# A change to a kernel

A Trainium2 kernel in Tile. Each change is traced through the code before it is run; then its result is given, and at the end why.

## The inputs

From the reference program:

~~~python
kernel_name = 'mk_conv_preact_d2_conv_nchw256_38b39b'
~~~

The reference program's inputs, by name, type and shape:

~~~text
x: float32 [8, 256, 64, 64]
L0_conv_w_qkv: float32 [768, 256]
L0_conv_w_kg: float32 [36, 192]
L0_conv_b_kg: float32 [36]
L0_conv_alpha: float32 []
L0_conv_beta: float32 []
L0_conv_w_proj: float32 [256, 256]
L1_conv_w_off: float32 [27, 256, 3, 3]
L1_conv_b_off: float32 [27]
L1_conv_w: float32 [256, 256, 3, 3]
~~~

## The kernel

This version passes the check below.

~~~python
from contextlib import ExitStack
import numpy as np
import concourse.bass as bass
import concourse.tile as tile
from concourse import mybir
from concourse._compat import with_exitstack
F32 = mybir.dt.float32
I32 = mybir.dt.int32
AF = mybir.ActivationFunctionType
ALU = mybir.AluOpType
AX = mybir.AxisListType
PSUM = bass.MemoryType.PSUM
DRAM = bass.MemoryType.DRAM
P = 128
C = 256
NT = C // P
H = W = 64
L = H * W
WP = W + 2
R = 8
N = R * W
NB = N // P
NC = H // R
KK = 9
HEADS = 4
NOM = 27
ENTRIES = (H + 2) * WP + 1
ES = 2 * C
T = 8
KT = T + 2
NK = KT * KT
TC = W // T
NH = 2
GROUP = 8
EPS = 1e-5
SLOTS = NC * KK
BLOCKS = SLOTS * NB
SUM_AHEAD = 6
SCALE_AHEAD = SUM_AHEAD + 2
GATHERS = 10
LEAD = SUM_AHEAD + GATHERS
STEPS = 2 * SLOTS
STEPS_AHEAD = 12
STEPS_FIRST = 7 + 1
@with_exitstack
def preact_kernel(ctx: ExitStack, tc: tile.TileContext, a: dict, out: bass.AP):
    nc = tc.nc
    x = a["x"]
    B = x.shape[0]
    const = ctx.enter_context(tc.tile_pool(name="const", bufs=1))
    dram = ctx.enter_context(tc.tile_pool(name="dram", bufs=1, space=DRAM))
    image = const.tile([P, NT, L], F32, tag="x", name="x")
    kept = [dram.tile([P, NT, L], F32, tag=f"x1{i}", name=f"x1{i}") for i in range(2)]
    sources = x.rearrange("b (t p) l -> b p t l", p=P)
    def load_chunk(b, c, queue=nc.sync):
        s = slice(c * N, (c + 1) * N)
        queue.dma_start(image[:, :, s], sources[b][:, :, s])
    def const_tile(name, shape, queue=nc.scalar):
        t = const.tile(shape, F32, tag=name, name=name)
        queue.dma_start(t, a[name])
        return t
    for c in (0, 2, 4, 6, 7):
        load_chunk(0, c)
    gp = ctx.enter_context(tc.tile_pool(name="gp", bufs=GATHERS))
    w_qkv = [gp.tile([96, 4, C], F32, tag="g", name=f"w_qkv{i}") for i in range(2)]
    for i in range(2):
        nc.scalar.dma_start(w_qkv[i], a["w_qkv"][:, 4 * i : 4 * i + 4, :])
    w_kgT = gp.tile([96, 8, KK], F32, tag="g", name="w_kgT")
    nc.scalar.dma_start(w_kgT, a["w_kgT"])
    for c in (1, 3, 5):
        load_chunk(0, c, nc.scalar)
    alpha = const_tile("alpha", [P, 1])
    gmat = const_tile("gmat", [P, P])
    bkg = const_tile("bkg", [P, 1])
    w_qkvT = const_tile("w_qkvT", [P, NT, 3 * C])
    ident = const_tile("ident", [P, P])
    near_k = const_tile("near_k", [P, NK])
    spread = const_tile("spread", [P, NK], nc.sync)
    near = const_tile("near", [NK, T * T], nc.sync)
    turn_y = const_tile("turn_y", [P, 3, KK], nc.sync)
    turn_x = const_tile("turn_x", [P, 3, 3], nc.sync)
    beta = const_tile("beta", [P, 1], nc.sync)
    w_projT = const_tile("w_projT", [P, NT, C], nc.sync)
    w_off = const_tile("w_off", [P, NT, KK, 32], nc.sync)
    b_off = const_tile("b_off", [P, 1], nc.sync)
    base = const_tile("base", [P, NC * NB, 2 * KK], nc.sync)
    eps = const.tile([P, 1], F32, tag="eps", name="eps")
    nc.vector.memset(eps, EPS)
    one = const.tile([P, 1], F32, name="one")
    nc.vector.memset(one, 1.0)
    wts2 = []
    for i in range(2):
        t = const.tile([P, NB, HEADS, 32], F32, tag=f"wts{i}", name=f"wts{i}")
        nc.vector.memset(t, 0.0)
        wts2.append(t)
    xns = [const.tile([P, NT, R + 2, WP], F32, tag=f"xn{i}", name=f"xn{i}") for i in range(3)]
    for t in xns:
        nc.gpsimd.memset(t, 0.0)
    kt = const.tile([P, NT, R + 2, WP], F32, tag="k", name="k")
    vt = const.tile([P, NT, TC, KT, KT], F32, tag="v", name="v")
    nc.gpsimd.memset(kt, 0.0)
    nc.gpsimd.memset(vt, 0.0)
    w_effT = const.tile([P, NT, P // 2], F32, tag="w_effT", name="w_effT")
    nc.vector.memset(w_effT, 0.0)
    zero = gp.tile([P, 2 * ES], F32, tag="g", name="zero")
    nc.vector.memset(zero, 0.0)
    tables = []
    for i in range(min(2, B)):
        t = dram.tile([ENTRIES, ES], F32, tag=f"table{i}", name=f"table{i}")
        tables.append(t)
        nc.sync.dma_start(t[:WP], zero[:WP, :ES])
        nc.sync.dma_start(
            t[WP - 1 : WP - 1 + H * WP].rearrange("(r x) e -> r (x e)", x=WP)[:, : 2 * ES],
            zero[:H],
        )
        for o in range(H * WP, ENTRIES, P):
            n = min(P, ENTRIES - o)
            nc.sync.dma_start(t[o : o + n], zero[:n, :ES])
    w_conv = const_tile("w_conv", [P, NT, KK, C], nc.sync)
    p1 = ctx.enter_context(tc.tile_pool(name="p1", bufs=1))
    p2 = ctx.enter_context(tc.tile_pool(name="p2", bufs=2))
    wp = ctx.enter_context(tc.tile_pool(name="wp", bufs=4))
    ps_a = ctx.enter_context(tc.tile_pool(name="ps_a", bufs=4, space=PSUM))
    ps_t = ctx.enter_context(tc.tile_pool(name="ps_t", bufs=2, space=PSUM))
    ps_o = ctx.enter_context(tc.tile_pool(name="ps_o", bufs=NT, space=PSUM))
    def psum_a(name):
        return ps_a.tile([P, 512], F32, tag="a", name=name)
    class Norm:
        def __init__(self, stats, name):
            self.name = name
            self.mv = mv = p1.tile([P, NT, 2], F32, tag="mv", name=f"mv_{name}")
            for ct in range(NT):
                nc.vector.bn_aggr(mv[:, ct, :], stats[:, ct].rearrange("p c s -> p (c s)"))
        def means(self):
            mv, name = self.mv, self.name
            ps = psum_a(f"gn_{name}")
            nc.tensor.matmul(ps[:, 0:NT], gmat, mv[:, :, 0], start=True, stop=True)
            self.gn = gn = p2.tile([P, 3, NT], F32, tag="gn", name=f"gn_{name}")
            nc.vector.tensor_copy(gn[:, 0, :], ps[:, 0:NT])
            self.d = d = p1.tile([P, NT], F32, tag="gnd", name=f"gnd_{name}")
            nc.vector.tensor_sub(d, mv[:, :, 0], gn[:, 0, :])
            nc.vector.tensor_mul(d, d, d)
            nc.vector.tensor_add(d, d, mv[:, :, 1])
        def ready(self):
            gn, name = self.gn, self.name
            ps = psum_a(f"gv_{name}")
            nc.tensor.matmul(ps[:, 0:NT], gmat, self.d, start=True, stop=True)
            std = p1.tile([P, NT], F32, tag="gns", name=f"gns_{name}")
            nc.scalar.activation(std, ps[:, 0:NT], AF.Sqrt, bias=eps)
            nc.vector.reciprocal(gn[:, 1, :], std)
            nc.vector.scalar_tensor_tensor(
                gn[:, 2, :], gn[:, 0, :], -1.0, gn[:, 1, :], ALU.mult, ALU.mult
            )
            return gn
    def folded():
        ps = psum_a("eff")[:, : NT * HEADS * KK].rearrange(
            "p (c h k) -> p c h k", c=NT, h=HEADS
        )
        for ct in range(NT):
            for h in range(HEADS):
                for i in range(2):
                    nc.tensor.matmul(
                        ps[:, ct, h, :],
                        w_qkv[h // 2][:, 2 * (h % 2) + i, ct * P : (ct + 1) * P],
                        w_kgT[:, 2 * h + i, :],
                        start=(i == 0),
                        stop=(i == 1),
                    )
        return ps
    def fold(ps):
        for ct in range(NT):
            nc.vector.tensor_scalar(
                w_effT[:, ct, 0 : HEADS * KK],
                ps[:, ct].rearrange("p h k -> p (h k)"),
                alpha,
                None,
                ALU.mult,
            )
        nc.vector.tensor_scalar(bkg, bkg, alpha, None, ALU.mult)
    def normed(xt, gn, c, at, above=None, cts=range(NT)):
        xn = xns[at]
        lo, hi = max(0, R * c - 1), min(H, R * c + R + 1)
        if above is not None:
            kept = 2 if c + 1 < NC else 1
            lo += kept
            nc.vector.tensor_scalar(
                xn[:, :, 0:kept, 1 : W + 1],
                xns[above][:, :, R : R + kept, 1 : W + 1],
                one,
                None,
                ALU.mult,
            )
        if c == 0 and 0 in cts:
            nc.vector.memset(xn[:, :, 0, :], 0.0)
        if c == NC - 1 and 0 in cts:
            nc.vector.memset(xn[:, :, R + 1, :], 0.0)
        even = lo + (hi - lo) // 2 * 2
        for a, b in [(lo, even)] + [(even, hi)] * (even < hi):
            o = a - (R * c - 1)
            for ct in cts:
                nc.vector.tensor_scalar(
                    xn[:, ct, o : o + b - a, 1 : W + 1],
                    xt[:, ct, a * W : b * W].rearrange("p (r w) -> p r w", w=W),
                    gn[:, 0, ct : ct + 1],
                    gn[:, 1, ct : ct + 1],
                    ALU.subtract,
                    ALU.mult,
                )
        return xn
    def strided(t, step, n, offset, size):
        ap = [list(d) for d in t.ap]
        return bass.AP(
            tensor=t.tensor, offset=t.offset + offset, ap=[ap[0], [step, n], *ap[1:-1], [1, size]]
        )
    def window(t, ct, k):
        dy, dx = divmod(k, 3)
        if ct is None:
            return t[:, :, dy : dy + R, dx : dx + W]
        return t[:, ct, dy : dy + R, dx : dx + W]
    stats0: dict = {}
    norm0: dict = {}
    def first_stats(b, c):
        if c == 0:
            stats0[b] = p2.tile([P, NT, NC, 6], F32, tag="stats0", name=f"stats0_{b}")
        for ct in range(NT):
            nc.vector.bn_stats(
                stats0[b][:, ct, c, :], image[:, ct, c * N : (c + 1) * N]
            )
        if c == NC - 1:
            norm0[b] = Norm(stats0[b], f"0_{b}")
    class Attention:
        G = NB * HEADS
        def __init__(self, b, c, xn, stats):
            self.c, self.u, self.xn, self.stats = c, f"{b}_{c}", xn, stats
            self.xt, self.b = image, b
        def q(self, m):
            if m == 0:
                self.qt = p1.tile([P, NT, N], F32, tag="q", name=f"q_{self.u}")
            ps = psum_a(f"psq_{self.u}_{m}")
            for ct in range(NT):
                nc.tensor.matmul(
                    ps,
                    w_qkvT[:, ct, m * P : (m + 1) * P],
                    window(self.xn, ct, 4),
                    start=(ct == 0),
                    stop=(ct == NT - 1),
                )
            nc.scalar.copy(
                self.qt[:, m].rearrange("p (t y x) -> p y t x", y=T, x=T),
                ps.rearrange("p (y t x) -> p y t x", y=T, x=T),
            )
        def carry_k(self):
            if self.c + 1 < NC:
                nc.scalar.copy(kt[:, :, 0:2, :], kt[:, :, R : R + 2, :])
        def carry_v(self):
            if self.c + 1 < NC:
                nc.scalar.copy(
                    vt[:, :, :, 0:2, :].rearrange("p c t y x -> p (c t) (y x)"),
                    vt[:, :, :, R : R + 2, :].rearrange("p c t y x -> p (c t) (y x)"),
                )
        def keyed(self, which, m, to):
            for lo, hi in [(0, 2)] * (self.c == 0) + [(2, R + 2)]:
                ps = psum_a(f"ps{'qkv'[which]}_{self.u}_{lo}_{m}")
                o = which * C + m * P
                for ct in range(NT):
                    nc.tensor.matmul(
                        ps[:, : (hi - lo) * W],
                        w_qkvT[:, ct, o : o + P],
                        self.xn[:, ct, lo:hi, 1 : W + 1],
                        start=(ct == 0),
                        stop=(ct == NT - 1),
                    )
                to(lo, hi, ps[:, : (hi - lo) * W].rearrange("p (r w) -> p r w", w=W))
        def k(self, m):
            self.keyed(
                1, m, lambda lo, hi, ps: nc.scalar.copy(kt[:, m, lo:hi, 1 : W + 1], ps)
            )
        def v(self, m):
            def to(lo, hi, ps):
                nc.scalar.copy(
                    vt[:, m, 1 : TC - 1, lo:hi, :], strided(ps, T, TC - 2, T - 1, KT)
                )
                nc.scalar.copy(
                    strided(vt[:, m, 0, lo:hi, :], (TC - 1) * NK - 1, 2, 1, KT - 1),
                    strided(ps, W - KT + 1, 2, 0, KT - 1),
                )
            self.keyed(2, m, to)
        def products(self, jj):
            if jj == 0:
                self.qk = p1.tile([P, NB, NT, 2, NK], F32, tag="qk", name=f"qk_{self.u}")
            qk = self.qk
            self.both = both = [psum_a(f"qk_{self.u}_{jj}_{h}") for h in range(2)]
            for ct in range(NT):
                for j in range(2):
                    for t in range(2):
                        o = 2 * (2 * jj + j) + t
                        for h in range(2):
                            r = slice(64 * h, 64 * h + 64)
                            n = (2 * j + ct) * NK
                            nc.tensor.matmul(
                                both[h][64 * t : 64 * t + 64, n : n + NK],
                                self.qt[r, ct, o * T * T : (o + 1) * T * T],
                                kt[r, ct, :, T * o : T * o + KT],
                                start=True,
                                stop=True,
                            )
            o = 4 * (jj + 1) * T * T
            holds[:] = [self.qt[:, NT - 1, o - 1 : o]]
        def masked(self, jj):
            for h in range(2):
                nc.vector.tensor_mul(
                    self.qk[:, 2 * jj : 2 * jj + 2, :, h, :],
                    self.both[h][:, : 4 * NK].rearrange("p (j c k) -> p j c k", j=2, c=NT),
                    near_k.unsqueeze(1).unsqueeze(1).to_broadcast([P, 2, NT, NK]),
                )
        def logits_1(self):
            G = self.G
            qk = self.qk.rearrange("p j c h (y x) -> p (j c h y) x", x=KT)
            by = p1.tile([P, G * KT, 3], F32, tag="tw", name=f"by_{self.u}")
            nc.vector.tensor_reduce(
                by, qk[:, :, 0:9].rearrange("p g (a x) -> p g x a", x=3), AX.X, ALU.add
            )
            nc.vector.tensor_add(by[:, :, 0], by[:, :, 0], qk[:, :, 9])
            self.by = by.rearrange("p (g y) x -> p g (y x)", y=KT)
        def logits_2(self):
            G, by = self.G, self.by
            self.lt = lt = p1.tile([P, G, KK], F32, tag="lt", name=f"lt_{self.u}")
            nc.vector.tensor_reduce(
                lt, by[:, :, 0:27].rearrange("p g (a k) -> p g k a", k=KK), AX.X, ALU.add
            )
            nc.vector.tensor_add(lt[:, :, 0:3], lt[:, :, 0:3], by[:, :, 27:30])
        def generated(self):
            ps = psum_a(f"gen_{self.u}")
            for ct in range(NT):
                nc.tensor.matmul(
                    ps[64 * ct : 64 * ct + 64, :],
                    w_effT[:, ct],
                    window(self.xn, ct, 4),
                    start=True,
                    stop=True,
                )
            self.gs = gs = p1.tile([P, N], F32, tag="gs", name=f"gs_{self.u}")
            nc.scalar.activation(
                gs.rearrange("p (t y x) -> p y t x", y=T, x=T),
                ps.rearrange("p (y t x) -> p y t x", y=T, x=T),
                AF.Identity,
                bias=bkg,
            )
        def turned(self):
            ps = psum_a(f"gt_{self.u}")
            for j in range(NB):
                nc.tensor.transpose(
                    ps[:, j * P : (j + 1) * P], self.gs[:, j * P : (j + 1) * P], ident
                )
            self.gt = ps
        def summed(self):
            ps, n = self.gt, HEADS * KK
            self.kb = kb = p1.tile([P, self.G, KK], F32, tag="kb", name=f"kb_{self.u}")
            nc.vector.tensor_reduce(
                kb.rearrange("p (j h) k -> p j (h k)", j=NB),
                ps.rearrange("p (j c k) -> p j k c", j=NB, c=NT)[:, :, 0:n],
                AX.X,
                ALU.add,
            )
        def softmax_1(self):
            G, u, lt = self.G, self.u, self.lt
            mx = p1.tile([P, G], F32, tag="mx", name=f"mx_{u}")
            nc.vector.tensor_reduce(mx, lt, AX.X, ALU.max)
            nc.vector.tensor_sub(lt, lt, mx.unsqueeze(2).to_broadcast([P, G, KK]))
            nc.scalar.activation(lt, lt, AF.Exp)
        def softmax_2(self):
            G, e = self.G, self.lt
            sm = p1.tile([P, G], F32, tag="sm", name=f"sm_{self.u}")
            nc.vector.tensor_reduce(sm, e, AX.X, ALU.add)
            nc.vector.reciprocal(sm, sm)
            nc.vector.tensor_mul(e, e, sm.unsqueeze(2).to_broadcast([P, G, KK]))
        def twisted(self):
            G, kb, u = self.G, self.kb, self.u
            tw = p1.tile([P, G, 3, KK], F32, tag="tw", name=f"tw_{u}")
            nc.vector.tensor_mul(
                tw,
                kb.unsqueeze(2).to_broadcast([P, G, 3, KK]),
                turn_y.unsqueeze(1).to_broadcast([P, G, 3, KK]),
            )
            nc.vector.tensor_reduce(
                kb.rearrange("p g (a x) -> p g a x", a=3),
                tw.rearrange("p g a (y x) -> p g a x y", y=3),
                AX.X,
                ALU.add,
            )
            tw = p1.tile([P, G * 3, 3, 3], F32, tag="tw", name=f"tx_{u}")
            nc.vector.tensor_mul(
                tw,
                kb.rearrange("p g (a x) -> p (g a) x", a=3)
                .unsqueeze(2)
                .to_broadcast([P, G * 3, 3, 3]),
                turn_x.unsqueeze(1).to_broadcast([P, G * 3, 3, 3]),
            )
            nc.vector.tensor_reduce(
                kb.rearrange("p g (a c) -> p (g a) c", c=3), tw, AX.X, ALU.add
            )
        def softmax_3(self):
            nc.vector.scalar_tensor_tensor(
                wts2[self.c % 2].rearrange("p j h k -> p (j h) k")[:, :, 0:KK],
                self.lt,
                beta,
                self.kb,
                ALU.mult,
                ALU.add,
            )
        def weights(self):
            ps = psum_a(f"w_{self.u}")
            for j in range(NB):
                nc.tensor.transpose(
                    ps[:, j * P : (j + 1) * P],
                    wts2[self.c % 2][:, j].rearrange("p h k -> p (h k)"),
                    ident,
                )
            self.wsb = p1.tile([P, N], F32, tag="gs", name=f"wsb_{self.u}")
            nc.scalar.copy(self.wsb, ps)
        def spread_weights(self):
            self.wk = []
            for h in range(HEADS):
                ps = psum_a(f"wk_{self.u}_{h}")
                nc.tensor.matmul(
                    ps[:NK],
                    spread[32 * h : 32 * h + KK],
                    self.wsb[32 * h : 32 * h + KK],
                    start=True,
                    stop=True,
                )
                wk = p2.tile([NK, N], F32, tag="wk", name=f"wk_{self.u}_{h}", bufs=HEADS)
                nc.vector.tensor_mul(
                    wk.rearrange("p (t n) -> p t n", n=T * T),
                    ps[:NK].rearrange("p (t n) -> p t n", n=T * T),
                    near.unsqueeze(1).to_broadcast([NK, TC, T * T]),
                )
                self.wk.append(wk)
        def keys(self, i):
            self.vk = p1.tile([NK, TC // NH, C], F32, tag="vk", name=f"vk_{self.u}_{i}")
            for j in range(TC // NH // 2):
                ps = psum_a(f"vk_{self.u}_{i}_{j}")
                for t in range(2):
                    o = TC // NH * i + 2 * j + t
                    for ct in range(NT):
                        nc.tensor.transpose(
                            ps[:NK, t * C + ct * P : t * C + (ct + 1) * P],
                            vt[:, ct, o].rearrange("p y x -> p (y x)"),
                            ident,
                        )
                nc.scalar.copy(
                    self.vk[:, 2 * j : 2 * j + 2, :].rearrange("p t c -> p (t c)"), ps[:NK]
                )
        def weighted(self, i):
            n = N // NH
            if i == 0:
                self.acc = p1.tile([P, NT, N], F32, tag="q", name=f"acc_{self.u}")
            av = psum_a(f"av_{self.u}_{i}").rearrange("p (m n) -> p m n", m=NT)
            for g in range(2):
                for t in range(TC // NH):
                    for h in range(2):
                        o = 64 * (2 * g + h)
                        nc.tensor.matmul(
                            av[64 * h : 64 * h + 64, g, t * T * T : (t + 1) * T * T],
                            self.vk[:, t, o : o + 64],
                            self.wk[2 * g + h][:, i * n + t * T * T : i * n + (t + 1) * T * T],
                            start=True,
                            stop=True,
                        )
            nc.scalar.copy(self.acc[:, :, i * n : (i + 1) * n], av)
            holds[:] = [self.vk[:, TC // NH - 1, C - 1 : C]]
        def project(self, m):
            ps = psum_a(f"proj_{self.u}_{m}")
            for ct in range(NT):
                nc.tensor.matmul(
                    ps,
                    w_projT[:, ct, m * P : (m + 1) * P],
                    self.acc[:, ct].rearrange("p (t y x) -> p y t x", y=T, x=T),
                    start=(ct == 0),
                    stop=(ct == NT - 1),
                )
            return ps
        def add(self, m, ps):
            x1 = self.xt[:, m, self.c * N : (self.c + 1) * N]
            nc.vector.tensor_add(x1, ps, x1)
        def second_stats(self):
            for ct in range(NT):
                nc.vector.bn_stats(
                    self.stats[:, ct, self.c, :],
                    self.xt[:, ct, self.c * N : (self.c + 1) * N],
                )
            if self.b + 1 == B:
                return
            s = slice(self.c * N, (self.c + 1) * N)
            nc.sync.dma_start(kept[self.b % 2][:, :, s], self.xt[:, :, s])
    def attention(b):
        xt = image
        first, only = b == 0, b + 1 == B
        jobs, due[:] = due[:], []
        gn = norm0[b]
        gn.means()
        for job in jobs[:1]:
            job()
        stats = p2.tile([P, NT, NC, 6], F32, tag="stats", name=f"stats1_{b}")
        yield None
        gn = gn.ready()
        yield None
        xn = normed(xt, gn, 0, 2)
        for job in jobs[1:2]:
            job()
        yield None
        d = added = None
        for c in range(NC):
            if c != 1:
                a_ = Attention(b, c, xn, stats)
                a_.q(0)
                if c == 0:
                    for job in jobs[2:3]:
                        job()
                if added:
                    added.second_stats()
                if c in (2, 4, 5, 6, 7) or only and c > 2:
                    yield None
                    if c == 2:
                        for job in jobs[4:5]:
                            job()
                a_.q(1)
                yield None if c in (0, 2) else "quiet"
            else:
                a_ = follows
            ahead_of = c + 1 < NC
            at = 2 * (c % 2)
            a_.k(0)
            if ahead_of:
                xn = normed(xt, gn, c + 1, at, cts=(0,))
            yield None if ahead_of else "quiet"
            a_.k(1)
            if ahead_of:
                normed(xt, gn, c + 1, at, cts=(1,))
            yield None if ahead_of else "quiet"
            if d and not first:
                d.keys(0)
            a_.products(0)
            if c == 0:
                for job in jobs[3:4]:
                    job()
            yield None if c == 0 else "quiet"
            a_.generated()
            a_.masked(0)
            yield None
            a_.products(1)
            a_.turned()
            yield "quiet"
            if d:
                d.weighted(0)
            else:
                a_.v(0)
            a_.masked(1)
            a_.summed()
            yield None
            a_.logits_1()
            a_.carry_k()
            if d:
                d.keys(1)
                d.carry_v()
                yield None
                a_.v(0)
                a_.logits_2()
                a_.softmax_1()
                yield None
                d.weighted(1)
                a_.twisted()
            else:
                a_.v(1)
                a_.logits_2()
                yield None
                a_.softmax_1()
                a_.twisted()
                follows = Attention(b, 1, xn, stats)
                follows.q(0)
            yield None
            if d:
                a_.v(1)
            else:
                follows.q(1)
            a_.softmax_2()
            a_.softmax_3()
            yield None
            if d:
                d.add(0, d.project(0))
                yield None
            a_.weights()
            if only and c == 2:
                yield "quiet"
            if d:
                d.add(1, d.project(1))
                added = d
            yield None
            a_.spread_weights()
            if first:
                a_.keys(0)
            yield None
            d = a_
        if not first:
            d.keys(0)
        added.second_stats()
        yield None
        d.weighted(0)
        yield "quiet"
        d.keys(1)
        yield "quiet"
        d.weighted(1)
        yield "quiet"
        if not first:
            later[0]()
        yield "quiet"
        d.add(0, d.project(0))
        d.add(1, d.project(1))
        d.second_stats()
        gn = Norm(stats, f"1_{b}")
        yield None
        if not first:
            later[1]()
        yield "quiet"
        gn.means()
        yield None
        gn.ready()
        yield gn.gn
    def prepare(b, gn):
        xt = image
        entries = tables[b % 2][: (H + 2) * WP].rearrange("(r x) e -> r x e", x=WP)
        zs: dict = {}
        def flat(c):
            zs[c] = []
            for ct in range(NT):
                z = p2.tile([P, N], F32, tag="wk", name=f"z_{b}_{c}_{ct}", bufs=HEADS)
                nc.scalar.activation(
                    z.rearrange("p (i h w) -> p h i w", h=2, w=W),
                    xt[:, ct, c * N : (c + 1) * N].rearrange("p (h i w) -> p h i w", h=2, w=W),
                    AF.Identity,
                    scale=gn[:, 1, ct : ct + 1],
                    bias=gn[:, 2, ct : ct + 1],
                )
                zs[c].append(z)
        def to_table(c):
            z = zs.pop(c)
            tag = ("qk", "vk", "q")[c % 3]
            ts = p1.tile([P, R // 2, C], F32, tag=tag, name=f"ts_{b}_{c}")
            for i in range(0, R // 2, 2):
                ps = psum_a(f"ptab_{b}_{c}_{i}").rearrange("p (j e) -> p j e", j=2)
                for j in range(2):
                    for ct in range(NT):
                        nc.tensor.transpose(
                            ps[:, j, ct * P : (ct + 1) * P],
                            z[ct][:, (i + j) * P : (i + j + 1) * P],
                            ident,
                        )
                nc.scalar.copy(ts[:, i : i + 2, :], ps)
            y = R * c
            for h in range(2):
                t = ts[W * h : W * h + W]
                ap = [list(d) for d in t.ap]
                pairs = bass.AP(
                    tensor=t.tensor, offset=t.offset, ap=[ap[0], [C, R // 2 - 1], [1, 2 * C]]
                )
                o = y + 1 + R // 2 * h
                nc.sync.dma_start(
                    entries[o : o + R // 2 - 1, 1 : W + 1].rearrange("r x e -> x r e"), pairs
                )
            for r, e, i in [(y + R // 2, 0, R // 2 - 1), (y, C, 0)]:
                for h in range(2):
                    nc.sync.dma_start(
                        entries[r + R // 2 * h, 1 : W + 1, e : e + C],
                        ts[W * h : W * h + W, i, :],
                    )
        class Offsets:
            def __init__(self, c, xn):
                self.c, self.xn = c, xn
            def part(self, lo, hi):
                if lo == 0:
                    self.ps = psum_a(f"om_{b}_{self.c}")
                for n in range(lo, hi):
                    k, ct = divmod(n, NT)
                    tail = n - (KK * NT - 2)
                    for half in range(1 if tail < 0 else 2):
                        g = n % 4 if tail < 0 else tail + 2 * half
                        cols, ys = slice(0, N), slice(0, R)
                        if tail >= 0:
                            cols = slice(half * N // 2, (half + 1) * N // 2)
                            ys = slice(half * R // 2, (half + 1) * R // 2)
                        nc.tensor.matmul(
                            self.ps[32 * g : 32 * g + 32, cols],
                            w_off[:, ct, k, :],
                            window(self.xn, ct, k)[:, ys],
                            start=(n < 4),
                            stop=(tail >= 0),
                        )
                if hi == KK * NT:
                    self.om = p1.tile([P, N], F32, tag="gs", name=f"om_{b}_{self.c}")
                    nc.scalar.activation(self.om, self.ps, AF.Identity, bias=b_off)
            def first(self):
                self.part(0, 8)
            def rest(self):
                self.part(8, KK * NT)
            def all(self):
                self.part(0, KK * NT)
            def turned(self, at=0):
                c = self.c
                ps = psum_a(f"omt_{b}_{c}")
                for j in range(NB):
                    nc.tensor.transpose(
                        ps[:, j * P : (j + 1) * P], self.om[:, j * P : (j + 1) * P], ident
                    )
                if at == 0:
                    turns[:] = [
                        p2.tile([P, 2 * NB, NOM], F32, tag="omt", name=f"omt_{b}_{c}", bufs=3)
                    ]
                nc.vector.tensor_reduce(
                    turns[0][:, at * NB : (at + 1) * NB],
                    ps.rearrange("p (b g o) -> p b o g", b=NB, g=4)[:, :, 0:NOM],
                    AX.X,
                    ALU.add,
                )
                return turns[0]
            def positions(self):
                positions(self.c, self.turned())
        turns: list = []
        def positions(c, omt, many=1):
            u = f"{b}_{c}"
            n = many * NB
            omt = omt[:, 0:n]
            def small(name, *shape, dt=F32):
                t = p1.tile([P, 2 * NB, *shape], dt, tag=name, name=f"{name}_{u}")
                return t[:, 0:n]
            mk = small("mk", KK)
            nc.scalar.activation(mk, omt[:, :, 18:27], AF.Sigmoid)
            pos = small("pos", 2 * KK)
            nc.vector.tensor_add(pos, omt[:, :, 0:18], base[:, c * NB : c * NB + n, :])
            nc.vector.tensor_scalar(pos, pos, -1.0, float(H), ALU.max, ALU.min)
            pi = small("pi", 2 * KK, dt=I32)
            nc.vector.tensor_copy(pi, pos)
            gt = small("gt", 2 * KK)
            nc.vector.tensor_sub(gt, pos, pi)
            fr = small("fr", KK, 2, 2).rearrange("p b k x y -> p (b k) x y")
            pos2 = pos.rearrange("p b (k d) -> p (b k) d", d=2)
            gt2 = gt.rearrange("p b (k d) -> p (b k) d", d=2)
            nc.vector.scalar_tensor_tensor(
                fr[:, :, :, 1], gt2, 0.0, gt2, ALU.is_lt, ALU.add
            )
            fl = small("fl", 2 * KK)
            fl2 = fl.rearrange("p b (k d) -> p (b k) d", d=2)
            nc.vector.tensor_sub(fl2, pos2, fr[:, :, :, 1])
            nc.vector.tensor_scalar(fr[:, :, :, 0], fr[:, :, :, 1], -1.0, 1.0, ALU.mult, ALU.add)
            nc.vector.tensor_mul(
                fr[:, :, 0, :],
                fr[:, :, 0, :],
                mk.rearrange("p b k -> p (b k)").unsqueeze(2).to_broadcast([P, n * KK, 2]),
            )
            idx = wp.tile([P, 2 * NB, KK], I32, tag="idx", name=f"idx_{u}")[:, 0:n]
            wt = wp.tile([P, 2 * NB, KK, 4], F32, tag="wt", name=f"wt_{u}")[:, 0:n]
            for m in range(many):
                found[b, c + m] = tuple(t[:, m * NB : (m + 1) * NB] for t in (idx, wt))
            nc.vector.tensor_mul(
                wt.rearrange("p b k (x y) -> p (b k) x y", y=2),
                fr[:, :, 0, :].unsqueeze(2).to_broadcast([P, n * KK, 2, 2]),
                fr[:, :, 1, :].unsqueeze(3).to_broadcast([P, n * KK, 2, 2]),
            )
            fi = small("fi", KK).rearrange("p b k -> p (b k)")
            nc.vector.tensor_scalar(
                fi, fl2[:, :, 0], float(WP * ES), float((WP + 1) * ES), ALU.mult, ALU.add
            )
            nc.vector.scalar_tensor_tensor(
                idx.rearrange("p b k -> p (b k)"),
                fl2[:, :, 1],
                float(ES),
                fi,
                ALU.mult,
                ALU.add,
            )
        xn = normed(xt, gn, 0, 0)
        flat(0)
        yield
        if b > 0:
            later[2]()
        yield
        if b + 1 == B:
            to_table(0)
            flat(1)
            yield
            o = Offsets(0, xn)
            o.all()
            flat(2)
            yield
            for c in range(1, NC):
                to_table(c)
                if c == 1:
                    o.positions()
                if c + 2 < NC:
                    flat(c + 2)
                if 1 < c < 6:
                    yield
                yield
            done = taken[b]
            for c, h in zip(range(1, NC), (1, 8, 13, 43, 48, 79, 84)):
                while done < STEPS + STEPS_AHEAD + h:
                    yield
                    done += 1
                o = Offsets(c, normed(xt, gn, c, c % 3))
                yield
                o.first()
                yield
                o.rest()
                yield
                o.positions()
                yield
                done += 4
            return
        def next_normed(c):
            xn = normed(xt, gn, c, c % 3, (c - 1) % 3)
            if c > NC - 4:
                flat(c)
            if c == 1:
                load_chunk(b + 1, 0)
            load_chunk(b + 1, c)
            return xn
        o, pairs = None, {}
        def turn(o):
            pairs[o.c // 2] = o.turned(o.c % 2)
        xn = {0: xn}
        def normed_at(c, part):
            for n in {
                (NC - 4, 0): [NC - 3],
                (NC - 4, 1): [NC - 2],
                (NC - 3, 0): [NC - 1],
            }.get((c, part), [c + 1] if part and c < NC - 4 else []):
                xn[n] = next_normed(n)
        for c in range(NC - 2):
            to_table(c)
            if o:
                turn(o)
            if c == 2:
                positions(0, pairs[0], 2)
            if c <= NC - 4:
                flat(c + 1)
            normed_at(c, 0)
            yield
            o = Offsets(c, xn[c])
            o.all()
            if c > 0:
                first_stats(b + 1, c - 1)
            normed_at(c, 1)
            yield
        to_table(NC - 2)
        six = Offsets(NC - 2, xn[NC - 2])
        first_stats(b + 1, NC - 3)
        yield
        to_table(NC - 1)
        turn(o)
        first_stats(b + 1, NC - 2)
        yield
        six.part(0, 6)
        first_stats(b + 1, NC - 1)
        yield
        six.part(6, 12)
        o = Offsets(NC - 1, xn[NC - 1])
        later[:] = [o.first, o.rest, o.positions]
        due[:] = [
            lambda: six.part(12, KK * NT),
            lambda: turn(six),
            lambda: positions(2, pairs[1], 2),
            lambda: positions(4, pairs[2], 2),
            lambda: positions(6, pairs[3]),
        ]
        yield "quiet"
    found: dict = {}
    later: list = []
    due: list = []
    taken: dict = {}
    def fronts():
        for b in range(B):
            gn = None
            taken[b] = 0
            for got in attention(b):
                gn = got
                taken[b] += 1
                yield got == "quiet"
            for got in prepare(b, gn):
                taken[b] += 1
                yield got == "quiet"
    state: dict = {}
    rows: dict = {}
    sums: dict = {}
    holds: list = []
    marks = const.tile([P, 2], F32, name="marks")
    held, rest = (marks[:, i : i + 1] for i in range(2))
    pause = const.tile([P, 160], F32, name="pause")
    def gather(i):
        if i >= B * BLOCKS:
            return
        b, n = divmod(i, BLOCKS)
        c, k, j = n // NB // KK, n // NB % KK, n % NB
        g = gp.tile([P, 4 * C], F32, tag="g", name=f"g_{i}")
        nc.gpsimd.indirect_dma_start(
            out=g,
            out_offset=None,
            in_=tables[b % 2],
            in_offset=bass.IndirectOffsetOnAxis(ap=found[b, c][0][:, j, k : k + 1], axis=1),
        )
        rows[i] = g
    def scale(i):
        if i >= B * BLOCKS:
            return
        b, n = divmod(i, BLOCKS)
        c, k, j = n // NB // KK, n // NB % KK, n % NB
        s = gp.tile([P, C], F32, tag="s", name=f"s_{i}", bufs=NB + SUM_AHEAD)
        g, w = rows.pop(i), found[b, c][1][:, j, k]
        nc.scalar.activation(s, g[:, 0:C], AF.Copy, scale=w[:, 0:1])
        sums[i] = s, g, w
    def sum_corners(i):
        work = [sums[n] for n in (i, i + 1) if n in sums]
        for q in range(1, 4):
            for s, g, w in work:
                nc.vector.scalar_tensor_tensor(
                    s, g[:, q * C : (q + 1) * C], w[:, q : q + 1], s, ALU.mult, ALU.add
                )
    def ahead(i):
        scale(i + SCALE_AHEAD)
        scale(i + SCALE_AHEAD + 1)
        if state.pop("quiet", False) or i >= (B - 1) * BLOCKS:
            nc.vector.memset(rest, 0.0)
        sum_corners(i + SUM_AHEAD)
    def gathers(i):
        if holds:
            nc.gpsimd.memset(holds.pop(), 0.0)
        last = i >= (B - 1) * BLOCKS
        if last and i % NB == 0:
            nc.gpsimd.tensor_copy(held, state["v", i // NB % SLOTS][:, NT - 1, N - 1 : N])
        for n in range(2):
            gather(i + LEAD + n)
            if last:
                nc.gpsimd.memset(pause, 0.0)
    def transposes(b, n):
        c, k = divmod(n, KK)
        u = f"{b}_{c}_{k}"
        pt = [ps_t.tile([P, NB, P], F32, tag="t", name=f"pt_{u}_{ct}") for ct in range(NT)]
        for j in range(NB):
            s = sums.pop(b * BLOCKS + NB * n + j)[0]
            for ct in range(NT):
                nc.tensor.transpose(pt[ct][:, j, :], s[:, ct * P : (ct + 1) * P], ident)
        v = p2.tile([P, NT, N], F32, tag="vt", name=f"vt_{u}")
        for ct in range(NT):
            nc.scalar.copy(v[:, ct, :], pt[ct].rearrange("p b n -> p (b n)"))
        state["v", n] = v
    def product(b, n, m):
        c, k = divmod(n, KK)
        if k == KK // 2 and m == 0:
            if b + 1 < B:
                r = p1.tile([P, NT, N], F32, tag="r", name=f"r_{b}_{c}")
                nc.sync.dma_start(r, kept[b % 2][:, :, c * N : (c + 1) * N])
                state["r"] = r
        if k == 0:
            state["po"] = state.get("po", [None] * NT)[:]
            if b + 1 == B and c % 2:
                state["po"][m] = psum_a(f"po_{b}_{c}_{m}")
            else:
                state["po"][m] = ps_o.tile([P, 512], F32, tag="o", name=f"po_{b}_{c}_{m}")
        po, v = state["po"], state["v", n]
        if m == NT - 1:
            del state["v", n]
        for ct in range(NT):
            nc.tensor.matmul(
                po[m],
                w_conv[:, ct, k, m * P : (m + 1) * P],
                v[:, ct, :],
                start=(k == 0 and ct == 0),
                stop=(b + 1 < B and k == KK - 1 and ct == NT - 1),
            )
        if b + 1 == B and k == KK - 1:
            x1 = image[:, m, c * N : (c + 1) * N]
            nc.tensor.matmul(po[m], ident, x1, start=False, stop=True)
    def finished(b, c, m):
        if m == 0:
            state["y"] = p1.tile([P, NT, N], F32, tag="y", name=f"y_{b}_{c}")
        nc.scalar.copy(state["y"][:, m], state["po"][m])
    def stored(b, c, m=slice(0, NT)):
        r = state["y"][:, m]
        if b + 1 < B:
            r, y = state["r"][:, m], r
            nc.vector.tensor_add(r, y, r)
        nc.sync.dma_start(
            out[b].rearrange("(t p) l -> p t l", p=P)[:, m, c * N : (c + 1) * N], r
        )
    ordered = {
        mybir.EngineType.PE,
        mybir.EngineType.Activation,
        mybir.EngineType.DVE,
        mybir.EngineType.Pool,
    }
    with tc.manual_schedule(engines=ordered):
        ps = folded()
        for c in (0, 2, 1, 4, 3, 6, 5, 7):
            first_stats(0, c)
        fold(ps)
        steps = fronts()
        for n in range(STEPS):
            next(steps, None)
        for n in range(STEPS_FIRST - 4):
            next(steps, None)
        for i in range(GATHERS):
            gather(i)
        for i in range(0, SUM_AHEAD, 2):
            if i == 0:
                scale(0)
                scale(1)
            scale(i + 2)
            scale(i + 3)
            sum_corners(i)
            gather(i + GATHERS)
            gather(i + GATHERS + 1)
            for n in range(2 if i == 0 else 1):
                next(steps, None)
        done = STEPS + STEPS_FIRST
        last = None
        for n in range(B * SLOTS + 1):
            late, last = last, None
            if n > 0 and n % KK == 0:
                last = divmod(n // KK - 1, NC)
            for m in range(NT):
                if n < B * SLOTS:
                    if m == 0:
                        transposes(*divmod(n, SLOTS))
                    if not last:
                        ahead(NB * n + 2 * m)
                if late and m == 0:
                    stored(*late)
                if n > 0:
                    product(*divmod(n - 1, SLOTS), m)
                if last:
                    finished(*last, m)
                    ahead(NB * n + 2 * m)
                    if n == B * SLOTS:
                        stored(*last, slice(m, m + 1))
                h = NT * n + m + 1
                goal = h * STEPS + min(h, STEPS) * (STEPS_AHEAD - STEPS_FIRST)
                while (done - STEPS - STEPS_FIRST) * STEPS < goal:
                    state["quiet"] = next(steps, True)
                    done += 1
                if n < B * SLOTS:
                    gathers(NB * n + 2 * m)
def _constants():
    p = np.arange(P)
    k = np.arange(KK)
    f = np.float32
    gmat = (p[:, None] // GROUP == p[None] // GROUP).astype(f) / f(GROUP)
    key, at = np.arange(NK), np.arange(T * T)
    ky, kx = key // KT, key % KT
    dy, dx = ky[:, None] - at // T, kx[:, None] - at % T
    near = ((dy >= 0) & (dy <= 2) & (dx >= 0) & (dx <= 2)).astype(f)
    spread = np.zeros((P, NK), f)
    for g in range(HEADS):
        spread[32 * g + ky % 3 * 3 + kx % 3, key] = 1
    a, i = np.arange(3)[:, None], np.arange(3)
    turns = ((i + np.arange(3)[:, None, None] - a) % 3 == 0).astype(f)
    turn_y = np.repeat(turns[p % (T * T) // T % 3], 3, axis=2)
    turn_x = turns[p % T % 3]
    base = np.zeros((P, NC * NB, KK, 2), f)
    base[..., 0] = (2 * np.arange(NC * NB)[None, :, None] + p[:, None, None] // W) + k // 3 - 1
    base[..., 1] = (p[:, None, None] % W) + k % 3 - 1
    return {
        "gmat": gmat,
        "spread": spread,
        "near": near,
        "near_k": np.concatenate([near.T, near.T]),
        "turn_y": turn_y,
        "turn_x": turn_x,
        "base": base.reshape(P, NC * NB, 2 * KK),
        "ident": np.eye(P, dtype=f),
    }
def _laid_out(x, w_qkv, w_kg, b_kg, alpha, beta, w_proj, w_off, b_off, w):
    off = np.zeros((P, NT, KK, 32), np.float32)
    off[..., :NOM] = w_off.reshape(NOM, NT, P, KK).transpose(2, 1, 3, 0)
    boff = np.zeros((P, 1), np.float32)
    boff[:NOM, 0] = b_off
    bkg = np.zeros((P, 1), np.float32)
    bkg[: HEADS * KK, 0] = b_kg.reshape(HEADS * KK)
    return {
        "x": x.reshape(x.shape[0], C, L),
        "w_qkvT": w_qkv.reshape(3 * C, NT, P).transpose(2, 1, 0),
        "w_qkv": w_qkv.reshape(8, 96, C).transpose(1, 0, 2),
        "w_kgT": w_kg.reshape(HEADS, KK, 2, 96).transpose(3, 0, 2, 1).reshape(96, 8, KK),
        "bkg": bkg,
        "alpha": np.broadcast_to(alpha.reshape(1, 1), (P, 1)),
        "beta": np.broadcast_to(beta.reshape(1, 1), (P, 1)),
        "w_projT": w_proj.reshape(C, NT, P).transpose(2, 1, 0),
        "w_off": off,
        "b_off": boff,
        "w_conv": w.reshape(C, NT, P, KK).transpose(2, 1, 3, 0),
    }
def kernel(**inputs):
    import concourse.bacc as _bacc
    from concourse.bass_utils import run_bass_kernel_spmd as _run
    v = {n.split("_conv_")[-1]: np.asarray(t) for n, t in inputs.items()}
    arrays = {f"in_{n}_dram": np.ascontiguousarray(t) for n, t in {**_laid_out(**v), **_constants()}.items()}
    nc = _bacc.Bacc("TRN2", target_bir_lowering=False, num_devices=1)
    args = {
        n[3:-5]: nc.dram_tensor(n, t.shape, mybir.dt.from_np(t.dtype), kind="ExternalInput").ap()
        for n, t in arrays.items()
    }
    b = v["x"].shape[0]
    out = nc.dram_tensor("out_0_dram", (b, C, L), F32, kind="ExternalOutput").ap()
    with tile.TileContext(nc) as tc:
        preact_kernel(tc, args, out)
    r = _run(nc, [arrays], core_ids=[0])
    return r.results[0]["out_0_dram"].reshape(b, C, H, W)
~~~

## The check

Each version is built for the chip and then run in the instruction-level simulator with its race detector on. The run must end, and the outputs must be finite and agree with the reference within bounds. A version can fail by a data race, a semaphore race, a deadlock, NaN or inf, wrong values, a read of memory that it has not written, or a refusal by the build. The simulator fills memory that was never written with NaN and refuses most reads of bytes that still belong to an earlier tile. Tile gives a tile its slot at its first write; tiles of one tag take their slots in the order in which the code first writes them, while other ready work may be reordered; a deadlock over slots is found when the kernel is built. The race detector takes semaphore waits and drains, with what follows from them, as order. Queue order serves between TensorE's matmuls and transposes, except in the row-tile case below; on another engine it does not order a compute instruction's write after an earlier compute instruction's read, whatever the distance. It also counts as data races, when nothing orders them, two engines on one PSUM bank and 32-partition quadrant, reads included; two matmuls from different row tiles of one tiling mode into one bank and quadrant; and two Pool instructions in which different Q7 cores both read or both write the same 16 partitions, the cores being counted from each operand's start partition. A wait on an engine's compute instruction covers its earlier compute instructions. Most reads of SBUF or PSUM bytes last written under another tensor's name are refused, padding included.

## Change 1, to the kernel above

~~~diff
--- before.py
+++ after.py
@@ -495,7 +495,7 @@
             nc.sync.dma_start(kept[self.b % 2][:, :, s], self.xt[:, :, s])
     def attention(b):
         xt = image
-        first, only = b == 0, b + 1 == B
+        first = b == 0
         jobs, due[:] = due[:], []
         gn = norm0[b]
         gn.means()
@@ -519,7 +519,7 @@
                         job()
                 if added:
                     added.second_stats()
-                if c in (2, 4, 5, 6, 7) or only and c > 2:
+                if c in (2, 4, 5, 6, 7):
                     yield None
                     if c == 2:
                         for job in jobs[4:5]:
@@ -590,8 +590,6 @@
                 d.add(0, d.project(0))
                 yield None
             a_.weights()
-            if only and c == 2:
-                yield "quiet"
             if d:
                 d.add(1, d.project(1))
                 added = d
@@ -725,6 +723,7 @@
             def positions(self):
                 positions(self.c, self.turned())
         turns: list = []
+        more = b + 1 < B
         def positions(c, omt, many=1):
             u = f"{b}_{c}"
             n = many * NB
@@ -783,45 +782,14 @@
         if b > 0:
             later[2]()
         yield
-        if b + 1 == B:
-            to_table(0)
-            flat(1)
-            yield
-            o = Offsets(0, xn)
-            o.all()
-            flat(2)
-            yield
-            for c in range(1, NC):
-                to_table(c)
-                if c == 1:
-                    o.positions()
-                if c + 2 < NC:
-                    flat(c + 2)
-                if 1 < c < 6:
-                    yield
-                yield
-            done = taken[b]
-            for c, h in zip(range(1, NC), (1, 8, 13, 43, 48, 79, 84)):
-                while done < STEPS + STEPS_AHEAD + h:
-                    yield
-                    done += 1
-                o = Offsets(c, normed(xt, gn, c, c % 3))
-                yield
-                o.first()
-                yield
-                o.rest()
-                yield
-                o.positions()
-                yield
-                done += 4
-            return
         def next_normed(c):
             xn = normed(xt, gn, c, c % 3, (c - 1) % 3)
             if c > NC - 4:
                 flat(c)
-            if c == 1:
+            if more and c == 1:
                 load_chunk(b + 1, 0)
-            load_chunk(b + 1, c)
+            if more:
+                load_chunk(b + 1, c)
             return xn
         o, pairs = None, {}
         def turn(o):
@@ -846,23 +814,44 @@
             yield
             o = Offsets(c, xn[c])
             o.all()
-            if c > 0:
+            if more and c > 0:
                 first_stats(b + 1, c - 1)
             normed_at(c, 1)
             yield
         to_table(NC - 2)
         six = Offsets(NC - 2, xn[NC - 2])
-        first_stats(b + 1, NC - 3)
+        if more:
+            first_stats(b + 1, NC - 3)
         yield
         to_table(NC - 1)
         turn(o)
-        first_stats(b + 1, NC - 2)
+        if more:
+            first_stats(b + 1, NC - 2)
         yield
         six.part(0, 6)
-        first_stats(b + 1, NC - 1)
+        if more:
+            first_stats(b + 1, NC - 1)
         yield
         six.part(6, 12)
         o = Offsets(NC - 1, xn[NC - 1])
+        if not more:
+            yield
+            six.part(12, KK * NT)
+            positions(2, pairs[1], 2)
+            yield
+            turn(six)
+            yield
+            for n in range(0, KK * NT, 6):
+                o.part(n, n + 6)
+                if n == 6:
+                    positions(4, pairs[2], 2)
+                yield
+            turn(o)
+            for n in range(8):
+                yield
+            positions(6, pairs[3], 2)
+            yield
+            return
         later[:] = [o.first, o.rest, o.positions]
         due[:] = [
             lambda: six.part(12, KK * NT),
@@ -875,17 +864,13 @@
     found: dict = {}
     later: list = []
     due: list = []
-    taken: dict = {}
     def fronts():
         for b in range(B):
             gn = None
-            taken[b] = 0
             for got in attention(b):
                 gn = got
-                taken[b] += 1
                 yield got == "quiet"
             for got in prepare(b, gn):
-                taken[b] += 1
                 yield got == "quiet"
     state: dict = {}
     rows: dict = {}
@@ -932,8 +917,8 @@
     def gathers(i):
         if holds:
             nc.gpsimd.memset(holds.pop(), 0.0)
-        last = i >= (B - 1) * BLOCKS
-        if last and i % NB == 0:
+        last = i + LEAD >= (B - 1) * BLOCKS
+        if i >= (B - 1) * BLOCKS and i % NB == 0:
             nc.gpsimd.tensor_copy(held, state["v", i // NB % SLOTS][:, NT - 1, N - 1 : N])
         for n in range(2):
             gather(i + LEAD + n)
~~~

### Trace

1. The hunks, in order.
- `attention`: `only` is removed, and with it the extra yield at c = 3 and the quiet one at c = 2 of the last image.
- `prepare`: `more = b + 1 < B` is added. The whole last-image branch goes, with its per-chunk `positions` and its waits on `taken`.
- `next_normed` and the `first_stats` calls are guarded by `more` (they touch `image`, `stats0`, `norm0`).
- A new `if not more:` tail finishes chunks 6 and 7 through `six`, `o`, `turn` and `positions` (tags `a`, `gs`, `omt`, `idx`, `wt`).
- `taken` is deleted.
- `gathers`: the `pause` memsets begin LEAD blocks earlier, while the copy into `held` keeps its old condition.

2. Names. `only` had two uses and both are gone. `taken` was used in the removed branch and in `fronts`, gone too. `more` is assigned before any closure that reads it is called. The last image leaves `due` empty, but `later[2]()` still finds the list set by the preceding image. No name is dangling.

3. Yield count for one image. `attention` gives 3 at the start. Then come 12 (c=0), 13 (c=1), 15 (c=2), 14 (c=3) and 4·15 (c=4..7), with 9 at the end: 126. `prepare` for an earlier image gives 2 + 12 + 4 = 18, together 144 = STEPS. In the last image, call 133 runs `positions(0, pairs[0], 2)`. Calls 141 and 142 run `to_table(6)` and `to_table(7)`, and 143 and 144 run `six.part(0, 6)` and `six.part(6, 12)`. Call 145 runs `six.part(12, 18)` and `positions(2)`; 146 runs `turn(six)`; 147 to 149 run the three `o.part`, with `positions(4)` in 148. Call 150 runs `turn(o)`, and `positions(6, ..., 2)` falls in call 158.

4. Is `found` filled before a gather looks it up? Block 288b+36c is gathered in the half-step h = 144b−7+18c. For h ≥ 144, `done` is 156+h, so local call 149+18c has run. For b = 1, c = 0, h = 137 gives 152+ceil(140.8) = 293, local 149 again. Chunk 0 needs 149 and has 133. Chunk 2 needs 185 and has 145. Chunk 4 needs 221 and has 148; chunk 6 needs 257 and has 158. With B = 1 the first gather follows call 148, also after 133. Every lookup succeeds.

5. Is the preceding image's chunk 7 still in time? `later[2]` runs at call 128 of the last image, which is 272 of the preceding one, and its first gather comes at 149+126 = 275. Without the two extra yields it comes two calls earlier than before, so the margin grows.

6. Are `idx` and `wt` slots (bufs=4) free? An earlier image takes five pairs of tiles: chunks 0-1, 2-3, 4-5, 6, 7. The last image's `positions(0)` needs 2-3 released, `positions(2)` needs 4-5, `positions(4)` needs 6 and `positions(6)` needs 7. The last reader of chunk 7 on Vector is `sum_corners` for blocks 288b−2 and 288b−1, called from `ahead(288b-8)`, h = 144b−3. Its scale on Scalar and its gather on Pool (h = 144b−8) are issued before that. Local call 158 falls at h = 144b+2, after `ahead` of that step. The eight bare yields put it there. `positions(4)` at 148 is h = 144b−8, while chunk 6 is last summed at h = 144b−21. `positions(2)` at h = 144b−11 follows chunk 5's last sum at 144b−39. No queue stands in front of the reads it waits for.

7. `omt` (bufs=3): `pairs[0..2]` take three slots and `pairs[3]` is first written at call 146. `pairs[0]` had its last read in call 133. `turn(o)` for chunk 7 has at=1 and writes 4..7 of the tile that `turn(six)` opened. `positions(6, pairs[3], 2)` reads 0..7, all written. Is `turns[0]` changed too early? `turn` of chunk 5 runs at 142, still into `pairs[2]`. Closed.

8. PSUM tag `a` (4 banks): `six.ps` lives 143 to 145, then one transpose bank, then `o.ps` 147 to 149. The odd-chunk `po` of the last image takes its banks only at n−1 = 72b+9, h near 144b+21, when fronts are finished. Starts fall on n < 4, one per 32-partition quadrant. The Trainium skill's PSUM page gives `has_written` per bank and quadrant, so the four starts do not clear each other. The parts 0-6, 6-12, 12-18 keep `lo == 0` and `hi == 18` once each.

9. `gs` (bufs=1): `om` of chunk 5 is read at 142, that of 6 is written 145 and read 146, that of 7 written 149 and read 150. No crossing.

10. Padded windows: chunk 6 sits in `xns[0]` and chunk 7 in `xns[1]`. `next_normed(7)` copies two... for c = 7 `kept` is 1, so one row comes from `xns[0]` row 8, image row 55. Then lo = 56, written from offset 1; row 9 is zeroed. Chunk 3, a middle one: two rows, 23 and 24, come from `xns[2]` rows 8 and 9, and lo = 25. Right values. Nothing rewrites either tile before 149.

11. `flat(5)` is called twice at c = 4, once by `c <= NC - 4` and once in `next_normed(5)`. The first pair of `wk` tiles is unread and released after its write; the second feeds `to_table(5)`. `flat(6)` takes the released slots and `flat(7)` follows `to_table(5)`. No cycle.

12. Does the last image survive in `image` until `nc.tensor.matmul(po[m], ident, x1, ...)` reads it? Both `load_chunk` calls are guarded by `more`, including chunk 0 at c == 1. It does, and no stats of a missing image are asked for.

13. Table completeness: `to_table(7)` at call 142 comes before the first gather of the image at 149 (148 for B = 1), so each gather is traced after all table writes and Tile adds the waits.

14. `holds` when two calls share a half-step: with B = 2 the pairs in image 1 are calls 9-10, 46-47, 83-84 and 120-121. Does any pair place a new `vk` or `q` tile between a hold and its memset? 9 holds `qt` and 10 is `v(0)`. 46 is `k(1)`. 83 is `weighted(1)` and 84 `v(1)`. 120 is `keys(1)`, while the hold of 119 was taken by a `gathers` between. None does.

15. `pause` memsets start at i = 288(B−1)−16. They write a Pool-only tile from partition 0 over all 128 partitions, so each core keeps its own. `held` still reads `state["v", ...]` only under the old condition, and that entry exists until `product` deletes it a step later.

16. Forecast: the riskiest new access is the write of the fourth `idx`/`wt` pair in the last image. It is closed by `for n in range(8): yield`, which sets it five half-steps after chunk 7's last sum. Image data, PSUM and lookups close as well, so the version should pass.

Verdict before the run: it passes the check (chance of passing: 91 in 100).

### Result

The version passed the check.

## Why change 1 passed

A near version deadlocked:

~~~text
DeadlockException: Deadlock detected!
Tile wt_7_6_45774 (needed by I-45775, InstTensorTensor from kernel.py::762) is waiting for a slot of tag 'wt' of pool 'wp' (bufs=4); all of that tag's slots are held by wt_6_7_44617, wt_7_0_44909, wt_7_2_45531, wt_7_4_45645.
Tile g_2022_45801 (needed by I-45804, InstDMACopy from kernel.py::887) is waiting for a slot of tag 'g' of pool 'gp' (bufs=10); all of that tag's slots are held by g_2012_45603, g_2013_45607, g_2014_45650, g_2015_45654, g_2016_45695, g_2017_45700, g_2018_45723, g_2019_45728, g_2020_45779, g_2021_45784.
If the tiles on a line above must be live at the same time, raise bufs= for their tag or give some of them another tag.
[cut]
~~~

From that version to this one:

~~~diff
--- before.py
+++ after.py
@@ -848,5 +848,6 @@
                 yield
             turn(o)
-            yield
+            for n in range(8):
+                yield
             positions(6, pairs[3], 2)
             yield
~~~

The easiest place to break is the new tail's `positions(6, pairs[3], 2)`. Its `wt` tile takes the slot of chunk 7 of the image before, since the tag has `bufs=4`. DVE is among the engines of `tc.manual_schedule(engines=ordered)`, so a Vector write that waits for a slot also holds back every later Vector instruction.

The slot's last reader is `sum_corners` for blocks 2014 and 2015, issued by `ahead(2008)` in half-step 1005. With `for n in range(8)` before it, `positions(6, ...)` falls in local call 158, half-step 1010, after that read.

The near version had one `yield` there. That gives call 151, half-step 1003, two before the read. The message agrees: `wt_7_6` waits while `wt_6_7`, `wt_7_0`, `wt_7_2` and `wt_7_4` hold the slots. `wt_6_7` could be freed only by Vector work queued behind the waiting multiply. `g_2022` waits as a consequence: `g_2012` is last read by the sums of half-step 1004, also behind it.

The rule comes from the check's text (slot at first write, slot deadlock found at build) and the message. The order comes from the code. The earlier pairs are safe: `positions(4, ...)` runs at half-step 1000, after chunk 6's last sum at 987.

On a chip. No chip run of this version is shown, and a pass in the simulator leaves that open.

The trace in hindsight. Step 6 decided it: the last read of chunk 7's `wt` at h = 144b−3 against the write at h = 144b+2, which for b = 7 are 1005 and 1010. The near version's deadlock shows that the bare yields are needed, as the step said. The call counts of step 3 (126, 18, 158), the lookups of step 4 and the call pairs of step 14 hold on recount. The pass settles in the simulator the open points on `omt`, PSUM, the doubled `flat(5)` and the windows. No step rested on left-out lines.

To carry over. When a generator's work is moved between yields on engines kept in program order, compute for each new tile the half-step of its first write and that of the last read of the tile whose slot it takes; where both are on one such engine, or the read waits for work queued behind the write, the read must be issued first.
